# A change to a kernel

A Trainium2 kernel in raw Bass. Each change is traced through the code before it is run; then its result is given, and at the end why.

## The inputs

The reference program's inputs, by name, type and shape:

~~~text
x: float32 [4, 256, 128]
ctx_768: float32 [4, 256, 96]
L0_attn_Wq: float32 [128, 128]
L0_attn_bq: float32 [128]
L0_attn_Wk: float32 [128, 128]
L0_attn_bk: float32 [128]
L0_attn_Wv: float32 [128, 128]
L0_attn_bv: float32 [128]
L0_attn_Wo: float32 [128, 128]
L0_attn_bo: float32 [128]
L0_xattn_Wq: float32 [128, 128]
L0_xattn_bq: float32 [128]
L0_xattn_Wk: float32 [96, 128]
L0_xattn_bk: float32 [128]
L0_xattn_Wv: float32 [96, 128]
L0_xattn_bv: float32 [128]
L0_ffn_Wqkv: float32 [6, 128, 3072]
L0_ffn_q_scale: float32 [6, 64]
L0_ffn_k_scale: float32 [6, 64]
L0_ffn_Wo: float32 [6, 1024, 128]
L0_ffn_ln_g: float32 [6, 128]
L0_ffn_ln_b: float32 [6, 128]
L0_ffn_W1: float32 [6, 128, 682]
L0_ffn_b1: float32 [6, 682]
L0_ffn_W2: float32 [6, 341, 128]
L0_ffn_b2: float32 [6, 128]
~~~

## The kernel

This version passes the check below. Parts that the changes do not touch are left out, as marked.

~~~python
import numpy as np
import concourse.bass as bass
from concourse import mybir
from contextlib import ExitStack
F32 = mybir.dt.float32
BF16 = mybir.dt.bfloat16
ALU = mybir.AluOpType
ACT = mybir.ActivationFunctionType
AX = mybir.AxisListType
P = 128
B, N, D = 4, 256, 128
T = B * N
DC = 96
DEPTH, HEADS, DH, WIN = 6, 16, 64, 32
INNER = HEADS * DH
QKV = 3 * INNER
FF = int(D * 4 * 2 / 3)
FCH = [128, 128, FF - 256]
NT = N // P
CH = 512
HC = CH // DH
SPAN = P + WIN
STW = SPAN + P
GROUPS = [(0, 3), (3, 6), (6, 9), (9, 12), (12, 14), (14, 16)]
NG = len(GROUPS)
VW = DH + 1
NCOL = 8
EPS = 1e-5
RSQRT_STEPS = 12
RSQRT_MAGIC = float(0x5F3759DF)
BIG = -1.0e30
def build(nc, a, out):
    ctx = ExitStack()
    with ctx:
        ctx.enter_context(nc.allow_low_precision(reason="shift of the softmax is rounded to bf16, and used alike in numerator and sum"))
        def sb(name, shape, dt=F32):
            return ctx.enter_context(nc.sbuf_tensor(name, shape, dt))
        def sem(name):
            return ctx.enter_context(nc.semaphore(name))
        wqkv = sb("wqkv", [P, QKV])
        wo = sb("wo", [P, 8, D])
        w1 = sb("w1", [P, 2 * FF])
# ... lines 43 to 73 left out
        qk_b2 = sb("qk_b", [P, 2, 2, 8, N], BF16)
# ... lines 75 to 91 left out
        ps = [ctx.enter_context(nc.psum_tensor(f"ps{i}", [P, 512], F32)) for i in range(8)]
        PF = ps[0:2]
        PA = ps[2:4]
        PO = ps[4:6]
        PB = ps[6:8]
# ... lines 97 to 103 left out
        pa_full = [sem(f"score_bank{i}_full") for i in range(2)]
        pb_full = [sem(f"back_bank{i}_full") for i in range(2)]
        s_rot = sem("rotation_tables_ready")
        s_raw = sem("raw_ready")
        s_sq = sem("squares_ready")
        s_ssq = sem("ssq_ready")
        s_clamp = sem("ssq_clamped")
        s_rn = sem("rnorm_steps")
        s_rmul = sem("rope_products_ready")
        s_radd = sem("rope_sum_ready")
        s_rope = sem("rope_ready")
        s_v = sem("v_ready")
        s_qkt = sem("qk_t_ready")
        s_negm = sem("negm_ready")
        s_negt = sem("negm_t_ready")
        s_probs = sem("probs_ready")
        s_av = sem("values_weighted")
        s_rsum = sem("rsum_ready")
        s_o = sem("o_ready")
        s_oth = sem("o_t_high_ready")
        s_ot = sem("o_t_ready")
        s_wh = {n: sem(f"{n}_high_ready") for n in ("wqkv", "wo", "w1", "w2")}
        s_ws = {n: sem(f"{n}_split") for n in ("wqkv", "wo", "w1", "w2")}
        s_xsh = sem("xs_high_ready")
        s_xss = sem("xs_split")
# ... lines 129 to 138 left out
        s_gate = sem("gate_ready")
        s_value = sem("value_ready")
        s_gelu = sem("gelu_ready")
        s_ffo = sem("feed_forward_output_ready")
        s_hid = sem("hid_ready")
# ... lines 144 to 149 left out
        def at(per_step, s, k):
            if type(s) is tuple:
                layer, b = s
                return layer * (B * per_step) + (b * per_step + k + 1)
            return s * per_step + k + 1
        def plus(s, n):
            if type(s) is tuple:
                layer, b = s
                return (layer + (b + n) // B, (b + n) % B) if (b + n) // B else (layer, b + n)
            return s + n
        def batch(s):
            return s[1] if type(s) is tuple else s % B
        def first(s):
            return type(s) is not tuple and s == 0
        def last_step(s):
            return type(s) is not tuple and s == DEPTH * B - 1
        F_USES, A_USES, B_USES = 10, (11, 10), (6, 5)
        OT = [(1, 0), (0, 0), (1, 1), (0, 1)]
        WO_, MEAN, VAR, RSTD, G01, C2, A01 = (0, 2), (1, 2), (0, 3), (1, 3), (0, 4), (1, 4), (0, 5)
        def chunk_of(slot):
            return (slot // 4, slot % 4) if slot < 8 else ((slot - 8) // 2, 4 + slot % 2)
        ROPE_SLOTS = (4, 5, 7, 8, 10, 11, 13, 14)
        FIRST_TURN = 9
        def chunk_use(slot):
            return slot // 2 if slot < 10 else 6
        def turn_use(n):
            return 5 if n < 2 else 6 + n // 2
        def last_layer(s):
            return type(s) is not tuple and s >= (DEPTH - 1) * B
        def has_next(s):
            return type(s) is tuple or layer_of(s) + 1 < DEPTH
        def layer_of(s):
            return s[0] if type(s) is tuple else s // B
        def rsqrt_guess(dve, dst, src, minus_half, done, count):
            tsc = nc.vector.tensor_scalar
            bits = lambda ap: ap.bitcast(mybir.dt.int32)
            tsc(bits(dst), bits(src), 1, None, ALU.logical_shift_right).then_inc(done, 1)
            tsc(minus_half, src, -0.5, None, ALU.mult).then_inc(done, 1)
            dve.wait_ge(done, count(0))
            tsc(bits(dst), bits(dst), -1.0, RSQRT_MAGIC, ALU.mult, ALU.add).then_inc(done, 1)
        def rsqrt(dve, dst, src, scratch, done, count):
            tt = nc.vector.tensor_tensor
            minus_half, tmp = scratch
            rsqrt_guess(dve, dst, src, minus_half, done, count)
            for n in range(3):
                dve.wait_ge(done, count(3 * n + 2))
                tt(tmp, dst, dst, ALU.mult).then_inc(done, 1)
                dve.wait_ge(done, count(3 * n + 3))
                tt(tmp, tmp, minus_half, ALU.mult).then_inc(done, 1)
                dve.wait_ge(done, count(3 * n + 4))
                nc.vector.scalar_tensor_tensor(out=dst, in0=tmp, scalar=1.5, in1=dst, op0=ALU.add,
                                               op1=ALU.mult).then_inc(done, 1)
# ... lines 202 to 212 left out
        WQ, WK, WV, WOT, XQ, XK, XV, SAME = range(8)
# ... lines 214 to 221 left out
        E_PE = ["q0", "q1", "k0", "k1", "v0", "v1", "s0", "s1", "att0", "att1", "wo0", "wo1", "mean0", "mean1",
                "var0", "var1", "xk0", "xk1", "xv0", "xv1", "xq0", "xq1", "sc0", "sc1", "sc2", "sc3", "tr0", "tr1", "tr2",
                "tr3", "xo0", "xo1", "xo2", "xo3", "mean2", "mean3", "var2", "var3"]
        E_ACT = ["exp0", "exp1", "exp2", "exp3", "att0", "att1", "sq0", "sq1", "soft0", "soft1", "soft2", "soft3",
                 "tr0", "tr1", "tr2", "tr3", "sq2", "sq3"]
        E_DVE = ["neg0", "neg1", "neg2", "neg3", "pos0", "pos1", "pos2", "pos3", "v0", "v1", "q0", "q1", "k0", "k1",
# ... lines 228 to 230 left out
        F_PE = ["mean0", "mean1", "var0", "var1"]
        F_ACT = ["sq0", "sq1"]
        F_DVE = ["sum0", "sum1", "yc0", "yc1", "var0", "var1", "y0", "y1"]
        N_ENTRY_LOADS = 25
        def entry_loads(eng):
            for dst, src in ([(x_nb, a["x_nb"]), (ecols[:, :], a["ecols"])]
                             + [(w_e[i][0:h, :], a[n]) for i, (n, h) in enumerate(
                                 (("wq", P), ("wk", P), ("wv", P), ("wot", P), ("xwq", P), ("xwk", DC), ("xwv", DC), ("same", P)))]
                             + [(vb1, a["bv"].broadcast_to([P, P])), (vb2, a["xbv"].broadcast_to([P, P])),
                                (ctx_t[0:DC, :], a["ctx_t"]), (mean_w[:, :], a["mean_w"]), (ident[:, :], a["ident"])]):
                eng.dma_start(dst, src).then_inc(e_load, 16)
            for dst, src in ((identb[:, :], a["identb"]), (mask_q[:, :, :], a["mask_q"]), (shift_k[:, :], a["shift_k"]),
                             (pick[:, :, :], a["pick"]), (rot_base[:, :, :], a["rot_base"])):
                eng.dma_start(dst, src).then_inc(s_const, 16)
        E_LOADS, C_LOADS = 15 * 16, 5 * 16
        def entry_tensor(pe):
# ... lines 247 to 273 left out
            for g in range(2):
                done(mm(ps[4 + g][:, :], w_e[WOT], half(att, g), start=True, stop=True))
            def norm_sums(src, ready, sq_ready, b0, b1):
                for g in range(2):
                    ready(g)
                    done(mm(ps[b0 + g][:, :], mean_w[:, :], half(src, g), start=True, stop=True))
                for g in range(2):
                    sq_ready(g)
                    done(mm(ps[b1 + g][:, :], mean_w[:, :], half(ysq, g), start=True, stop=True))
# ... lines 283 to 315 left out
            norm_sums(y, lambda g: dve_did(f"y{2 + g}"), lambda g: act_did(f"sq{2 + g}"), 4, 6)
        def entry_scalar(act):
            fn = nc.scalar.activation
            done = lambda ins: ins.then_inc(e_act, 1)
            pe_did = lambda name: act.wait_ge(e_pe, E_PE.index(name) + 1)
            dve_did = lambda name: act.wait_ge(e_dve, E_DVE.index(name) + 1)
            for i in range(4):
                dve_did(f"neg{i}")
# ... lines 324 to 376 left out
            def norm(k, b0, b1):
                for g in range(2):
                    pe_did(f"mean{k + g}")
                    if g == 0:
                        dve_did(f"y{k + 1}")
                    done(tt(half(yc, g), half(y, g), ps[b0 + g][:, :], ALU.subtract))
                for g in range(2):
                    pe_did(f"var{k + g}")
                    done(tsc(half(yvar, g), ps[b1 + g][:, :], EPS, None, ALU.add))
            def entry_rsqrt(k):
                dve_did(f"var{k + 1}")
                start = RSQRT_STEPS * (k // 2)
                rsqrt(dve, yrstd, yvar, (y, ysq), e_rstd, lambda i: start + i + 1)
                dve.wait_ge(e_rstd, start + RSQRT_STEPS)
# ... lines 391 to 431 left out
        def entry_gpsimd(pool):
            nc.gpsimd.memset(warm[:, :], 0.0).then_inc(s_zero, 1)
            nc.gpsimd.memset(gate[:, 2, :], 0.0).then_inc(s_zero, 1)
            nc.gpsimd.memset(value[:, 2, :], 0.0).then_inc(s_zero, 1)
            nc.gpsimd.memset(v[:, :, :, :].rearrange("p a t (h e) -> p (a t h) e", e=VW)[:, :, DH:VW], 1.0).then_inc(s_zero, 1)
        def final_tensor(pe):
            dve_did = lambda name: pe.wait_ge(f_dve, F_DVE.index(name) + 1)
            for g in range(2):
                dve_did(f"sum{g}")
                nc.tensor.matmul(ps[g][:, :], mean_w[:, :], half(y, g), start=True, stop=True).then_inc(f_pe, 1)
            for g in range(2):
                pe.wait_ge(f_act, g + 1)
                nc.tensor.matmul(ps[2 + g][:, :], mean_w[:, :], half(ysq, g), start=True, stop=True).then_inc(f_pe, 1)
        def final_scalar(act):
            for g in range(2):
                act.wait_ge(f_dve, F_DVE.index(f"yc{g}") + 1)
                nc.scalar.activation(half(ysq, g), half(yc, g), ACT.Square).then_inc(f_act, 1)
        def final_vector(dve):
# ... lines 450 to 465 left out
        def final_store(eng):
            for g in range(2):
                eng.wait_ge(f_dve, F_DVE.index(f"y{g}") + 1)
                eng.dma_start(out[:, g * CH:(g + 1) * CH], half(y, g)).then_inc(s_out, 16)
            eng.wait_ge(s_out, 32)
        block = ctx.enter_context(nc.Block())
        def iteration(s, turn, back_a, scores, back_b, shift, finish_a, head, back_slot, proj_slot, finish_slot, back_tail, tail,
                      do_back=True, do_finish=True, do_attend=True, do_proj=True):
            for n in range(4):
                if do_back:
                    back_a(s, n)
                if do_attend:
                    if n == 0:
                        turn(plus(s, 1), 7)
                    else:
                        scores(plus(s, 1), n - 1)
            if do_attend:
                scores(plus(s, 1), 3)
            if do_back:
                back_b(s)
            if do_attend:
                shift(plus(s, 1))
            if do_finish:
                finish_a(plus(s, -1))
            for slot in range(HEADS):
                if do_proj:
                    proj_slot(plus(s, 2), slot)
                if do_attend:
                    head(plus(s, 1), slot)
                if do_proj and slot >= FIRST_TURN:
                    turn(plus(s, 2), slot - FIRST_TURN)
                if do_finish:
                    finish_slot(plus(s, -1), slot)
                if do_back:
                    back_slot(s, slot)
            if do_back:
                back_tail(s)
            if do_attend:
                tail(plus(s, 1))
        def run(fori, turn, back_a, scores, back_b, shift, finish_a, head, back_slot, proj_slot, finish_slot, back_tail, tail):
            stages = (turn, back_a, scores, back_b, shift, finish_a, head, back_slot, proj_slot, finish_slot, back_tail, tail)
            for slot in range(HEADS):
                proj_slot(0, slot)
# ... lines 509 to 524 left out
        PIECE = 1024
        def pieces(name):
            return range(0, whole[name][0].shape[1], PIECE)
        def split_high(eng, name, layer, last_use):
            w, hi, _, loaded = whole[name]
            eng.wait_ge(loaded, layer * 16 + 16)
            last_use()
            for c in pieces(name):
                end = min(c + PIECE, w.shape[1])
                nc.scalar.copy(hi[:, c:end], w[:, c:end]).then_inc(s_wh[name], 1)
        def split_rest(eng, name, layer):
            w, hi, lo, _ = whole[name]
            n = len(pieces(name))
            for k, c in enumerate(pieces(name)):
                end = min(c + PIECE, w.shape[1])
                eng.wait_ge(s_wh[name], layer * n + (k + 1))
                nc.gpsimd.tensor_tensor(lo[:, c:end], w[:, c:end], hi[:, c:end], ALU.subtract).then_inc(s_ws[name], 1)
        def weight_ready(eng, name, layer):
            n = len(pieces(name))
            eng.wait_ge(s_ws[name], layer * n + n)
        def mm3(out_ap, w, x, start, stop):
            for k, (i, j) in enumerate(((0, 0), (0, 1), (1, 0))):
                last = nc.tensor.matmul(out_ap, w[i], x[j], start=start and k == 0, stop=stop and k == 2,
                                        skip_group_check=True)
            return last
        @block.sync
        def _(sp):
            def load(layer, what):
                if what == "wqkv":
                    sp.dma_start(wqkv[:, :], a["wqkv"][layer, :, :]).then_inc(s_wqkv, 16)
                elif what == "qks":
                    sp.dma_start(qk_scale[:, :], a["qk_scale"][layer, :, :].broadcast_to([P, 4 * DH])).then_inc(s_qks, 16)
                elif what == "wo":
                    sp.dma_start(wo[:, :, :], a["wo"][layer, :, :, :].rearrange("c p n -> p c n")).then_inc(s_wo, 16)
                elif what == "w1":
                    sp.dma_start(w1[:, :], a["w1"][layer, :, :]).then_inc(s_w1, 16)
                elif what == "w2":
                    sp.dma_start(w2[:, :, :], a["w2"][layer, :, :, :].rearrange("c p n -> p c n")).then_inc(s_w2, 16)
                elif what == "cols":
                    sp.dma_start(cols[:, :], a["cols"][layer, :, :]).then_inc(s_cols, 16)
                elif what == "b2":
                    sp.dma_start(b2[:, :], a["b2"][layer, :, :]).then_inc(s_b2, 16)
            entry_loads(sp)
            for what in ("wqkv", "qks", "wo", "w1", "w2", "cols", "b2"):
                load(0, what)
            with sp.Fori(0, DEPTH - 1) as layer:
                weight_ready(sp, "wqkv", layer)
                load(layer + 1, "wqkv")
                sp.wait_ge(s_rot, layer + 1)
                load(layer + 1, "qks")
                for what in ("wo", "w1", "w2"):
                    weight_ready(sp, what, layer)
                    load(layer + 1, what)
                sp.wait_ge(s_value, at(3, (layer, B - 1), 2))
                load(layer + 1, "cols")
                sp.wait_ge(s_x2, at(1, (layer, B - 1), 0) + 1)
                load(layer + 1, "b2")
            final_store(sp)
        @block.tensor
        def _(pe):
            mm = nc.tensor.matmul
            def front_bank_read(s, bank, use):
                if use == 0:
                    if not first(s):
                        pe.wait_ge(s_qkt, at(8, s, 6 + bank) - 8)
                elif use in (6, 8, 9):
                    pe.wait_ge(s_qkt, at(8, s, 2 * max(use - 7, 0) + bank))
                else:
                    before = bank + (10 if use == 7 else 2 * (use - 1))
                    if before < 8:
                        pe.wait_ge(s_sq, at(8, s, before))
                    else:
                        pe.wait_ge(s_v, at(4, s, before - 8))
            def proj_slot(s, slot):
                if slot >= 12:
                    return
                b = batch(s)
                t, c = chunk_of(slot)
                if slot == 0:
                    pe.wait_ge(s_xss, B if first(s) else at(1, s, 0))
                    if b == 0:
                        weight_ready(pe, "wqkv", layer_of(s))
                bank, use = slot % 2, chunk_use(slot)
                front_bank_read(s, bank, use)
                mm3(PF[bank][:, :], [xs_s[:, i, b, t * P:(t + 1) * P] for i in range(2)],
                    [wqkv_s[:, i, c * CH:(c + 1) * CH] for i in range(2)], True, True).then_inc(pf_full[bank], 1)
            def turn(s, n):
                t, c = divmod(n, 4)
                bank, use = n % 2, turn_use(n)
                pe.wait_ge(s_rope, at(8, s, n))
                front_bank_read(s, bank, use)
                for j in range(4):
                    last = nc.tensor.transpose(PF[bank][:, j * P:(j + 1) * P],
                                               rope[:, t, c * CH + j * P:c * CH + (j + 1) * P], ident[:, :])
                last.then_inc(pf_full[bank], 1)
            def scores(s, n):
                t, par = divmod(n, 2)
                qk_b = qk_b2[:, batch(s) % 2]
                if n == 0:
                    pe.wait_ge(s_qkt, at(8, s, 7))
                if t == 1:
                    pe.wait_ge(s_negm, at(4, s, par))
                elif not first(s):
                    pe.wait_ge(s_probs, at(HEADS, s, 14 + par) - HEADS)
                mm(PA[par][:, :], identb[:, :], mask_q[:, t, :], start=True, stop=False, skip_group_check=True)
                r = 64 * par
                for hh in range(8):
                    for u in range(4):
                        w = 4 * t + u
                        lo = max(w - 1, 0) * WIN
                        n = (w + 1) * WIN - lo
                        last = mm(PA[par][32 * u:32 * u + 32, hh * 64 + 64 - n:hh * 64 + 64],
                                  qk_b[r:r + 64, 0, hh, w * WIN:(w + 1) * WIN],
                                  qk_b[r:r + 64, 1, hh, lo:lo + n], start=False, stop=(hh == 7 and u == 3),
                                  skip_group_check=True)
                last.then_inc(pa_full[par], 1)
            def shift(s):
                pe.wait_ge(s_negm, at(4, s, 3))
                for t in range(NT):
                    last = nc.tensor.transpose(negt_ps[0:HEADS, t * P:(t + 1) * P], negm[:, t, :], identb[:, :])
                last.then_inc(pa_full[0], 1)
            def head(s, h):
                par, hh = h % 2, h // 2
                r = 64 * par
                qk_t = qk_t2[:, batch(s) % 2]
                bank = PA[par]
                if h < 2:
                    pe.wait_ge(s_negt, at(1, s, 0))
                else:
                    pe.wait_ge(s_probs, at(HEADS, s, h - 2))
                mm(bank[:, 0:STW], pick[:, h, :], shift_k[:, :], start=True, stop=False, skip_group_check=True)
                mm(bank[:, 0:SPAN], qk_t[r:r + 64, 1, hh, 0:P], qk_t[r:r + 64, 0, hh, 0:SPAN],
                   start=False, stop=False, skip_group_check=True)
                mm(bank[:, SPAN:STW], qk_t[r:r + 64, 1, hh, P:N], qk_t[r:r + 64, 0, hh, P:N],
                   start=False, stop=True, skip_group_check=True).then_inc(pa_full[par], 1)
                if h > 0:
                    weigh(s, h - 1)
# ... lines 662 to 677 left out
            def tail(s):
                weigh(s, HEADS - 1)
            def back_a(s, n):
                if n == 0:
                    pe.wait_ge(s_o, at(NG, s, 2))
                elif n == 2:
                    pe.wait_ge(s_o, at(NG, s, NG - 1))
                half, t = divmod(n, 2)
                bank = OT[n][0]
                if n >= 2:
                    pe.wait_ge(s_ot, at(4, s, n - 2))
                elif first(s):
                    pe.wait_ge(s_x2, 1)
                else:
                    pe.wait_ge(s_value, at(3, plus(s, -1), (0, 2)[n]))
                for j in range(4):
                    c = half * 4 + j
                    last = nc.tensor.transpose(PB[bank][:, j * P:(j + 1) * P], o[:, t, c * P:(c + 1) * P], ident[:, :])
                last.then_inc(pb_full[bank], 1)
            def back_b(s):
                pe.wait_ge(s_ot, at(4, s, 3))
                if batch(s) == 0:
                    weight_ready(pe, "wo", layer_of(s))
                for c in range(8):
                    last = mm3(PB[0][:, 0:N], [wo_s[:, i, c, :] for i in range(2)], [o_t[:, i, c, :] for i in range(2)],
                               c == 0, c == 7)
                last.then_inc(pb_full[0], 1)
            def expand(bank, col, c, gate_part):
                m, w0 = FCH[c], gate_part * FF + c * P
                return mm3(PB[bank][0:m, col:col + N], [w1_s[:, i, w0:w0 + m] for i in range(2)],
                           [xg_s[:, i, :] for i in range(2)], True, True)
            def back_slot(s, slot):
                if slot == 1:
                    pe.wait_ge(s_x1, at(1, s, 0))
                    mm(PB[1][:, 0:N], mean_w[:, :], xs_f[:, :], start=True, stop=True).then_inc(pb_full[1], 1)
                elif slot == 4:
                    pe.wait_ge(s_xsq, at(1, s, 0))
                    pe.wait_ge(s_xt, at(1, s, 0))
                    for t in range(NT):
                        last = mm(PB[0][:, t:t + 1], xsq[:, t * P:(t + 1) * P], mean_w[:, 0:1], start=True, stop=True,
                                  skip_group_check=True)
                    last.then_inc(pb_full[0], 1)
                elif slot == 9:
                    pe.wait_ge(s_rstd, at(RSQRT_STEPS, s, RSQRT_STEPS - 1))
                    for t in range(NT):
                        last = mm(PB[1][:, t * P:(t + 1) * P], rstd[:, t:t + 1].broadcast_to([P, P]), ident[:, :],
                                  start=True, stop=True, skip_group_check=True)
                    last.then_inc(pb_full[1], 1)
                elif slot == 13:
                    pe.wait_ge(s_xgs, at(2, s, 1))
                    if not first(s):
                        pe.wait_ge(s_x2, at(1, s, 0))
                    if batch(s) == 0:
                        weight_ready(pe, "w1", layer_of(s))
                    expand(0, 0, 0, 1)
                    expand(0, N, 1, 1).then_inc(pb_full[0], 1)
                elif slot == 14:
                    expand(1, 0, 2, 1)
                    expand(1, N, 2, 0).then_inc(pb_full[1], 1)
                elif slot == 15:
                    pe.wait_ge(s_gate, at(3, s, 1))
                    expand(0, 0, 0, 0)
                    expand(0, N, 1, 0).then_inc(pb_full[0], 1)
            def finish_slot(s, slot):
                if slot == 8:
                    pe.wait_ge(s_hids, at(1, s, 0))
                    if batch(s) == 0:
                        weight_ready(pe, "w2", layer_of(s))
                    if last_step(s):
                        pe.wait_ge(s_value, at(3, s, 2))
                    else:
                        pe.wait_ge(s_var, at(1, plus(s, 1), 0))
                    for c in range(3):
                        m = FCH[c]
                        last = mm3(PB[0][:, 0:N], [w2_s[0:m, i, c, :] for i in range(2)],
                                   [hid_s[0:m, i, c, :] for i in range(2)], c == 0, c == 2)
                    last.then_inc(s_ffo, 1)
            nothing = lambda *_: None
            entry_tensor(pe)
            pe.wait_ge(s_const, C_LOADS)
            pe.wait_ge(s_zero, 4)
            run(pe.Fori, turn, back_a, scores, back_b, shift, nothing, head, back_slot, proj_slot, finish_slot, nothing, tail)
            final_tensor(pe)
        @block.scalar
        def _(act):
            fn = nc.scalar.activation
            def proj_slot(s, slot):
                if slot == 12 and batch(s) == B - 1 and has_next(s):
                    split_high(act, "wqkv", layer_of(s) + 1, lambda: act.wait_ge(pf_full[1], at(F_USES, s, 6)))
                if slot >= 12:
                    return
                t, c = chunk_of(slot)
                bank, use = slot % 2, chunk_use(slot)
                act.wait_ge(pf_full[bank], at(F_USES, s, use))
                if c < 4:
                    n = t * 4 + c
                    if not (first(s) and n < 4):
                        act.wait_ge(s_rmul, at(8, s, n) - 4)
                    nc.scalar.copy(raw[:, c * CH:(c + 1) * CH], PF[bank][:, :]).then_inc(s_raw, 1)
                    if not (first(s) and n < 2):
                        act.wait_ge(s_ssq, at(8, s, n) - 2)
                    fn(sq[:, n % 2, :], PF[bank][:, :], ACT.Square).then_inc(s_sq, 1)
                else:
                    h0 = (c - 4) * HC
                    dst = v[:, batch(s) % 2, t, h0 * VW:(h0 + HC) * VW].rearrange("p (h e) -> p h e", e=VW)[:, :, 0:DH]
                    nc.scalar.copy(dst, PF[bank][:, :].rearrange("p (h e) -> p h e", e=DH)).then_inc(s_v, 1)
            def turn(s, n):
                t, c = divmod(n, 4)
                par = n % 2
                qk_t, qk_b = qk_t2[:, batch(s) % 2], qk_b2[:, batch(s) % 2]
                act.wait_ge(pf_full[par], at(F_USES, s, turn_use(n)))
                src = PF[par][:, :].rearrange("p (j t) -> p j t", j=4)
                j0 = (c % 2) * 4
                nc.scalar.copy(qk_b[:, c // 2, j0:j0 + 4, t * P:(t + 1) * P], src)
                nc.scalar.copy(qk_t[:, c // 2, j0:j0 + 4, t * P:(t + 1) * P], src).then_inc(s_qkt, 1)
            def back_a(s, n):
                half, t = divmod(n, 2)
                bank, use = OT[n]
                act.wait_ge(pb_full[bank], at(B_USES[bank], s, use))
                nc.scalar.copy(o_t[:, 0, half * 4:half * 4 + 4, t * P:(t + 1) * P],
                               PB[bank][:, :].rearrange("p (j t) -> p j t", j=4)).then_inc(s_oth, 1)
            def head(s, h):
                par, hh = h % 2, h // 2
                use = (3 if par == 0 else 2) + hh
                act.wait_ge(pa_full[par], at(A_USES[par], s, use))
                if not (first(s) and h < 4):
                    act.wait_ge(s_av, at(HEADS, s, h) - 4)
                fn(probs[:, h % 4, :], PA[par][:, 0:STW], ACT.Exp).then_inc(s_probs, 1)
            def back_slot(s, slot):
                if slot == 3:
                    act.wait_ge(s_xc, at(1, s, 0))
                    fn(xsq[:, :], xc[:, :], ACT.Square).then_inc(s_xsq, 1)
                elif slot in (14, 15):
                    if batch(s) == 0 and slot == 14:
                        act.wait_ge(s_cols, layer_of(s) * 16 + 16)
                    if slot == 14 and not first(s):
                        act.wait_ge(s_hids, at(1, plus(s, -1), 0))
                    (bank, use), chunks = (G01, (0, 1)) if slot == 14 else (C2, (2,))
                    act.wait_ge(pb_full[bank], at(B_USES[bank], s, use))
                    for c in chunks:
                        m, col = FCH[c], c % 2 * N
                        fn(gate[0:m, c, :], PB[bank][0:m, col:col + N], ACT.Identity, bias=cols[0:m, 5 + c:6 + c]).then_inc(s_gate, 1)
                if slot == 15 and batch(s) == B - 1 and has_next(s):
                    for name, use in (("wo", WO_), ("w1", A01)):
                        split_high(act, name, layer_of(s) + 1,
                                   lambda: act.wait_ge(pb_full[0], at(B_USES[0], s, use[1])))
            def finish_a(s):
                act.wait_ge(s_gate, at(3, s, 2))
                flat = gate[:, :, :].rearrange("p c n -> p (c n)")
                fn(flat, flat, ACT.Gelu).then_inc(s_gelu, 1)
                if not last_step(s):
                    fn(warm[:, :], warm[:, :], ACT.Exp, scale=0.0)
                act.wait_ge(s_hid, at(1, s, 0))
                if not first(s):
                    act.wait_ge(s_ffo, at(1, s, 0) - 1)
                nc.scalar.copy(hid_s[:, 0].rearrange("p c n -> p (c n)"),
                               gate[:, :, :].rearrange("p c n -> p (c n)")).then_inc(s_hidh, 1)
            def finish_slot(s, slot):
                if slot == 10:
                    b = batch(s)
                    if not last_layer(s):
                        act.wait_ge(s_xsa, at(1, plus(s, B), 0))
                        nc.scalar.copy(xs_s[:, 0, b, :], xs_a[:, b, :]).then_inc(s_xsh, 1)
                    if b == B - 1 and has_next(s):
                        split_high(act, "w2", layer_of(s) + 1, lambda: act.wait_ge(s_ffo, at(1, s, 0)))
            nothing = lambda *_: None
            entry_scalar(act)
            for name in ("wqkv", "wo", "w1", "w2"):
                split_high(act, name, 0, lambda: None)
            act.wait_ge(s_xsa, B)
            for b in range(B):
                nc.scalar.copy(xs_s[:, 0, b, :], xs_a[:, b, :]).then_inc(s_xsh, 1)
            run(act.Fori, turn, back_a, nothing, nothing, nothing, finish_a, head, back_slot, proj_slot, finish_slot, nothing, nothing)
            final_scalar(act)
        @block.vector
        def _(dve):
            tt, tsc = nc.vector.tensor_tensor, nc.vector.tensor_scalar
            def combine(s, n):
                t, c = divmod(n, 4)
                ch = rope[:, t, c * CH:(c + 1) * CH]
                dve.wait_ge(s_rmul, at(8, s, n))
                tt(ch, ch, rope_b[:, c * CH:(c + 1) * CH], ALU.add).then_inc(s_radd, 1)
            def normalise(s, n):
                t, c = divmod(n, 4)
                if c == 0:
                    dve.wait_ge(s_rn, at(2 * RSQRT_STEPS, s, RSQRT_STEPS * (t + 1) - 1))
                dve.wait_ge(s_radd, at(8, s, n))
                ch3 = rope[:, t, c * CH:(c + 1) * CH].rearrange("p (h e) -> p h e", e=DH)
                tt(ch3, ch3, rnorm[:, t, c * HC:(c + 1) * HC].unsqueeze(2).broadcast_to([P, HC, DH]),
                   ALU.mult).then_inc(s_rope, 1)
            def proj_slot(s, slot):
                if slot == 0 and batch(s) == 0:
                    dve.wait_ge(s_qks, layer_of(s) * 16 + 16)
                    if not first(s):
                        dve.wait_ge(s_rmul, at(8, s, 0) - 1)
                    tt(rot[:, :, :], rot_base[:, :, :], qk_scale[:, :].unsqueeze(1).broadcast_to([P, NT, 4 * DH]),
                       ALU.mult).then_inc(s_rot, 1)
                if slot < 8:
                    n = slot
                    t, c = divmod(n, 4)
                    dve.wait_ge(s_sq, at(8, s, n))
                    nc.vector.tensor_reduce(ssq[:, t, c * HC:(c + 1) * HC], sq[:, n % 2, :].rearrange("p (h e) -> p h e", e=DH),
                                            AX.X, ALU.add).then_inc(s_ssq, 1)
                if slot in (3, 9):
                    t = slot // 8
                    dve.wait_ge(s_ssq, at(8, s, 4 * t + 3))
                    tsc(ssq_c[:, t, :], ssq[:, t, :], 1e-24, None, ALU.max).then_inc(s_clamp, 1)
                    dve.wait_ge(s_clamp, at(2, s, t))
                    if not first(s):
                        dve.wait_ge(s_rope, at(8, s, 4 * t + 3) - 8)
                    rsqrt(dve, rnorm[:, t, :], ssq_c[:, t, :], (minus_half_ssq[:, t, :], rn_tmp[:, :]), s_rn,
                          lambda i: at(2 * RSQRT_STEPS, s, RSQRT_STEPS * t + i))
                if slot in ROPE_SLOTS:
                    n = ROPE_SLOTS.index(slot)
                    combine(s, n)
                    normalise(s, n)
            def back_a(s, n):
                half, t = divmod(n, 2)
                bank = OT[n][0]
                out_cols = slice(half * 4, half * 4 + 4), slice(t * P, (t + 1) * P)
                dve.wait_ge(s_oth, at(4, s, n))
                tt(o_t[:, 1, out_cols[0], out_cols[1]], PB[bank][:, :].rearrange("p (j t) -> p j t", j=4),
                   o_t[:, 0, out_cols[0], out_cols[1]], ALU.subtract).then_inc(s_ot, 1)
            def scores(s, n):
                t, par = divmod(n, 2)
                dve.wait_ge(pa_full[par], at(A_USES[par], s, t))
                nc.vector.tensor_reduce(negm[:, t, :].rearrange("p (h two) -> p two h", two=2)[:, par, :],
                                        PA[par][:, :].rearrange("p (h k) -> p h k", h=8), AX.X, ALU.max,
                                        negate=True).then_inc(s_negm, 1)
            def shift(s):
                dve.wait_ge(pa_full[0], at(A_USES[0], s, 2))
                nc.vector.tensor_copy(shift_k[0:HEADS, 0:SPAN], negt_ps[0:HEADS, 0:SPAN])
                nc.vector.tensor_copy(shift_k[0:HEADS, SPAN:STW], negt_ps[0:HEADS, P:N]).then_inc(s_negt, 1)
            def evacuate(s, g):
                lo, hi = GROUPS[g]
                n = hi - lo
                dve.wait_ge(s_av, at(HEADS, s, hi - 1))
                src = PO[g % 2][:, 0:NT * n * VW].rearrange("p (t h e) -> p t h e", t=NT, e=VW)
                nc.vector.reciprocal(rsum[:, :, lo:hi], src[:, :, :, DH]).then_inc(s_rsum, 1)
                dve.wait_ge(s_rsum, at(NG, s, g))
                tt(o[:, :, lo * DH:hi * DH].rearrange("p t (h e) -> p t h e", e=DH), src[:, :, :, 0:DH],
                   rsum[:, :, lo:hi].unsqueeze(3).broadcast_to([P, NT, n, DH]), ALU.mult).then_inc(s_o, 1)
            def head(s, h):
                for g, (lo, hi) in enumerate(GROUPS[:-1]):
                    if h == hi + 1:
                        evacuate(s, g)
            def tail(s):
                evacuate(s, NG - 1)
            def shifted(dst, bank, b, op):
                op(dst[0:64, :], bank[0:64, 0:N], x_t[0:64, b, :])
                return op(dst[64:P, 1:N], bank[64:P, 0:N - 1], x_t[64:P, b, 0:N - 1])
            def back_b(s):
                b = batch(s)
                dve.wait_ge(pb_full[0], at(B_USES[0], s, WO_[1]))
                shifted(xs_f, PB[0], b, lambda d, p, x: tt(d, p, x, ALU.add)).then_inc(s_x1, 1)
            def back_slot(s, slot):
# ... lines 934 to 937 left out
                if slot == 2:
                    dve.wait_ge(pb_full[1], at(B_USES[1], s, MEAN[1]))
                    tt(xc[:, :], xs_f[:, :], PB[1][:, 0:N], ALU.subtract).then_inc(s_xc, 1)
                elif slot == 6:
                    dve.wait_ge(pb_full[0], at(B_USES[0], s, VAR[1]))
                    tsc(var[:, :], PB[0][:, 0:NT], EPS, None, ALU.add).then_inc(s_var, 1)
                    dve.wait_ge(s_var, at(1, s, 0))
                    if not first(s):
                        dve.wait_ge(pb_full[1], at(B_USES[1], s, RSTD[1]) - B_USES[1])
                    rsqrt(dve, rstd[:, :], var[:, :], (minus_half_var[:, :], rstd_tmp[:, :]), s_rstd,
                          lambda i: at(RSQRT_STEPS, s, i))
                elif slot == 11:
                    dve.wait_ge(pb_full[1], at(B_USES[1], s, RSTD[1]))
                    tt(xc[:, :], xc[:, :], PB[1][:, 0:N], ALU.mult).then_inc(s_xn, 1)
                    dve.wait_ge(s_xn, at(1, s, 0))
                    if b == 0:
                        dve.wait_ge(s_cols, layer_of(s) * 16 + 16)
                    tsc(xc[:, :], xc[:, :], cols[:, 0:1], cols[:, 1:2], ALU.mult, ALU.add).then_inc(s_xg, 1)
                    dve.wait_ge(s_xg, at(1, s, 0))
                    nc.vector.tensor_copy(xg_s[:, 0, :], xc[:, :]).then_inc(s_xgs, 1)
                    dve.wait_ge(s_xgs, at(2, s, 0))
                    tt(xg_s[:, 1, :], xc[:, :], xg_s[:, 0, :], ALU.subtract).then_inc(s_xgs, 1)
                elif slot == 15:
                    values(s, C2, (2,))
            def back_tail(s):
                values(s, A01, (0, 1))
            def values(s, where, chunks):
                bank, use = where
                dve.wait_ge(pb_full[bank], at(B_USES[bank], s, use))
                if where == C2:
                    dve.wait_ge(s_gate, at(3, s, 2))
                    if not first(s):
                        dve.wait_ge(s_hid, at(1, plus(s, -1), 0))
                for c in chunks:
                    m, col = FCH[c], N if c else 0
                    tsc(value[0:m, c, :], PB[bank][0:m, col:col + N], cols[0:m, 2 + c:3 + c], None, ALU.add).then_inc(s_value, 1)
            def finish_slot(s, slot):
                if slot == 9:
                    b = batch(s)
                    dve.wait_ge(s_ffo, at(1, s, 0))
                    if b == 0:
                        dve.wait_ge(s_b2, layer_of(s) * 16 + 16)
                    add = lambda d, p, x, bias: nc.vector.scalar_tensor_tensor(out=d, in0=p, scalar=bias, in1=x,
                                                                              op0=ALU.add, op1=ALU.add)
                    if not last_layer(s):
                        add(xs_a[0:64, b, :], PB[0][0:64, 0:N], x_t[0:64, b, :], b2[0:64, :])
                        add(xs_a[64:P, b, 1:N], PB[0][64:P, 0:N - 1], x_t[64:P, b, 0:N - 1], b2[64:P, :]).then_inc(s_xsa, 1)
                        dve.wait_ge(s_xsa, at(1, plus(s, B), 0))
                    add(x_t[:, b, :], PB[0][:, 0:N], x_t[:, b, :], b2[:, :]).then_inc(s_x2, 1)
            nothing = lambda *_: None
# ... lines 988 to 992 left out
        def _(pool):
            tt = nc.gpsimd.tensor_tensor
            def products(s, t, c):
                n = t * 4 + c
                kind = c // 2
                if n == 0 and batch(s) == 0:
                    pool.wait_ge(s_rot, layer_of(s) + 1)
                pool.wait_ge(s_raw, at(8, s, n))
                if not first(s):
                    pool.wait_ge(pf_full[n % 2], at(F_USES, s, turn_use(n)) - F_USES)
                ch = slice(c * CH, (c + 1) * CH)
                if not (first(s) and n < 4):
# ... lines 1005 to 1013 left out
                tt(b3[:, :, hf:DH], x3[:, :, 0:hf], tb[:, :, hf:DH].broadcast_to([P, HC, hf]), ALU.mult).then_inc(s_rmul, 1)
            def proj_slot(s, slot):
                if 1 <= slot < 9:
                    products(s, *divmod(slot - 1, 4))
                if slot == 13 and batch(s) == B - 1 and has_next(s):
                    split_rest(pool, "wqkv", layer_of(s) + 1)
            def back_slot(s, slot):
                if slot == 15 and batch(s) == B - 1 and has_next(s):
                    for name in ("wo", "w1"):
                        split_rest(pool, name, layer_of(s) + 1)
            def finish_a(s):
                pool.wait_ge(s_gelu, at(1, s, 0))
                pool.wait_ge(s_value, at(3, s, 2))
                tt(gate[:, :, :], gate[:, :, :], value[:, :, :], ALU.mult).then_inc(s_hid, 1)
                pool.wait_ge(s_hidh, at(1, s, 0))
                tt(hid_s[:, 1], gate[:, :, :], hid_s[:, 0], ALU.subtract).then_inc(s_hids, 1)
            def finish_slot(s, slot):
                if slot == 12:
                    b = batch(s)
                    if not last_layer(s):
                        pool.wait_ge(s_xsh, at(1, plus(s, B), 0))
                        tt(xs_s[:, 1, b, :], xs_a[:, b, :], xs_s[:, 0, b, :], ALU.subtract).then_inc(s_xss, 1)
                    if b == B - 1 and has_next(s):
                        split_rest(pool, "w2", layer_of(s) + 1)
            nothing = lambda *_: None
            entry_gpsimd(pool)
            for name in ("wqkv", "wo", "w1", "w2"):
                split_rest(pool, name, 0)
            for b in range(B):
# ... lines 1043 to 1046 left out
def tables():
# ... lines 1048 to 1062 left out
    later = np.tile(win, (4, 1))
    start = later.copy()
    start[0:WIN, 0:WIN] = BIG
    mask_q = np.stack([np.tile(start, (1, 8)), np.tile(later, (1, 8))], 1).astype(bf)
# ... lines 1067 to 1087 left out
def kernel(**inputs):
# ... lines 1089 to 1092 left out
    A, X, L = "L0_attn_", "L0_xattn_", "L0_ffn_"
# ... lines 1094 to 1115 left out
    for name, x in arrays.items():
        x = np.ascontiguousarray(x)
        data[f"in_{name}"] = x
        aps[name] = nc.dram_tensor(f"in_{name}", x.shape, mybir.dt.from_np(x.dtype), kind="ExternalInput").ap()
    out = nc.dram_tensor("out_t", (D, T), F32, kind="ExternalOutput").ap()
# ... lines 1121 to 1124 left out
~~~

## The check

Each version is built for the chip and then run in the instruction-level simulator with its race detector on. The run must end, and the outputs must be finite and agree with the reference within bounds. A version can fail by a data race, a semaphore race, a deadlock, NaN or inf, wrong values, a read of memory that it has not written, or a refusal by the build. The simulator fills memory that was never written with NaN and refuses most reads of bytes that still belong to an earlier tile.

## Change 1, to the kernel above

~~~diff
--- before.py
+++ after.py
@@ -113,6 +113,7 @@
         s_radd = sem("rope_sum_ready")
         s_rope = sem("rope_ready")
         s_v = sem("v_ready")
+        s_qkb = sem("qk_b_ready")
         s_qkt = sem("qk_t_ready")
         s_negm = sem("negm_ready")
         s_negt = sem("negm_t_ready")
@@ -163,9 +164,9 @@
             return type(s) is not tuple and s == 0
         def last_step(s):
             return type(s) is not tuple and s == DEPTH * B - 1
-        F_USES, A_USES, B_USES = 10, (11, 10), (6, 5)
-        OT = [(1, 0), (0, 0), (1, 1), (0, 1)]
-        WO_, MEAN, VAR, RSTD, G01, C2, A01 = (0, 2), (1, 2), (0, 3), (1, 3), (0, 4), (1, 4), (0, 5)
+        F_USES, A_USES, B_USES = 10, (11, 10), (5, 6)
+        OT = [(0, 0), (1, 0), (0, 1), (1, 1)]
+        WO_, MEAN, VAR, RSTD, G01, C2, A01 = (0, 2), (1, 2), (0, 3), (1, 3), (1, 4), (0, 4), (1, 5)
         def chunk_of(slot):
             return (slot // 4, slot % 4) if slot < 8 else ((slot - 8) // 2, 4 + slot % 2)
         ROPE_SLOTS = (4, 5, 7, 8, 10, 11, 13, 14)
@@ -472,13 +473,12 @@
         def iteration(s, turn, back_a, scores, back_b, shift, finish_a, head, back_slot, proj_slot, finish_slot, back_tail, tail,
                       do_back=True, do_finish=True, do_attend=True, do_proj=True):
             for n in range(4):
+                if do_attend and n == 0:
+                    turn(plus(s, 1), 7)
                 if do_back:
                     back_a(s, n)
-                if do_attend:
-                    if n == 0:
-                        turn(plus(s, 1), 7)
-                    else:
-                        scores(plus(s, 1), n - 1)
+                if do_attend and n > 0:
+                    scores(plus(s, 1), n - 1)
             if do_attend:
                 scores(plus(s, 1), 3)
             if do_back:
@@ -488,10 +488,12 @@
             if do_finish:
                 finish_a(plus(s, -1))
             for slot in range(HEADS):
-                if do_proj:
+                if do_proj and slot < FIRST_TURN:
                     proj_slot(plus(s, 2), slot)
                 if do_attend:
                     head(plus(s, 1), slot)
+                if do_proj and slot >= FIRST_TURN:
+                    proj_slot(plus(s, 2), slot)
                 if do_proj and slot >= FIRST_TURN:
                     turn(plus(s, 2), slot - FIRST_TURN)
                 if do_finish:
@@ -576,6 +578,7 @@
                     weight_ready(sp, what, layer)
                     load(layer + 1, what)
                 sp.wait_ge(s_value, at(3, (layer, B - 1), 2))
+                sp.wait_ge(s_gate, at(3, (layer, B - 1), 2))
                 load(layer + 1, "cols")
                 sp.wait_ge(s_x2, at(1, (layer, B - 1), 0) + 1)
                 load(layer + 1, "b2")
@@ -621,7 +624,7 @@
                 t, par = divmod(n, 2)
                 qk_b = qk_b2[:, batch(s) % 2]
                 if n == 0:
-                    pe.wait_ge(s_qkt, at(8, s, 7))
+                    pe.wait_ge(s_qkb, at(8, s, 7))
                 if t == 1:
                     pe.wait_ge(s_negm, at(4, s, par))
                 elif not first(s):
@@ -648,6 +651,8 @@
                 r = 64 * par
                 qk_t = qk_t2[:, batch(s) % 2]
                 bank = PA[par]
+                if h == 0:
+                    pe.wait_ge(s_qkt, at(8, s, 7))
                 if h < 2:
                     pe.wait_ge(s_negt, at(1, s, 0))
                 else:
@@ -690,6 +695,8 @@
                     pe.wait_ge(s_x2, 1)
                 else:
                     pe.wait_ge(s_value, at(3, plus(s, -1), (0, 2)[n]))
+                    if n == 0:
+                        pe.wait_ge(s_gate, at(3, plus(s, -1), 2))
                 for j in range(4):
                     c = half * 4 + j
                     last = nc.tensor.transpose(PB[bank][:, j * P:(j + 1) * P], o[:, t, c * P:(c + 1) * P], ident[:, :])
@@ -725,26 +732,27 @@
                     last.then_inc(pb_full[1], 1)
                 elif slot == 13:
                     pe.wait_ge(s_xgs, at(2, s, 1))
+                    if batch(s) == 0:
+                        weight_ready(pe, "w1", layer_of(s))
+                    expand(1, 0, 0, 1)
+                    expand(1, N, 1, 1).then_inc(pb_full[1], 1)
+                elif slot == 14:
                     if not first(s):
                         pe.wait_ge(s_x2, at(1, s, 0))
-                    if batch(s) == 0:
-                        weight_ready(pe, "w1", layer_of(s))
-                    expand(0, 0, 0, 1)
-                    expand(0, N, 1, 1).then_inc(pb_full[0], 1)
-                elif slot == 14:
-                    expand(1, 0, 2, 1)
-                    expand(1, N, 2, 0).then_inc(pb_full[1], 1)
+                    expand(0, 0, 2, 1)
+                    expand(0, N, 2, 0).then_inc(pb_full[0], 1)
                 elif slot == 15:
                     pe.wait_ge(s_gate, at(3, s, 1))
-                    expand(0, 0, 0, 0)
-                    expand(0, N, 1, 0).then_inc(pb_full[0], 1)
+                    expand(1, 0, 0, 0)
+                    expand(1, N, 1, 0).then_inc(pb_full[1], 1)
             def finish_slot(s, slot):
                 if slot == 8:
                     pe.wait_ge(s_hids, at(1, s, 0))
                     if batch(s) == 0:
                         weight_ready(pe, "w2", layer_of(s))
                     if last_step(s):
-                        pe.wait_ge(s_value, at(3, s, 2))
+                        pe.wait_ge(s_value, at(3, s, 0))
+                        pe.wait_ge(s_gate, at(3, s, 2))
                     else:
                         pe.wait_ge(s_var, at(1, plus(s, 1), 0))
                     for c in range(3):
@@ -788,7 +796,7 @@
                 act.wait_ge(pf_full[par], at(F_USES, s, turn_use(n)))
                 src = PF[par][:, :].rearrange("p (j t) -> p j t", j=4)
                 j0 = (c % 2) * 4
-                nc.scalar.copy(qk_b[:, c // 2, j0:j0 + 4, t * P:(t + 1) * P], src)
+                nc.scalar.copy(qk_b[:, c // 2, j0:j0 + 4, t * P:(t + 1) * P], src).then_inc(s_qkb, 1)
                 nc.scalar.copy(qk_t[:, c // 2, j0:j0 + 4, t * P:(t + 1) * P], src).then_inc(s_qkt, 1)
             def back_a(s, n):
                 half, t = divmod(n, 2)
@@ -818,9 +826,9 @@
                         m, col = FCH[c], c % 2 * N
                         fn(gate[0:m, c, :], PB[bank][0:m, col:col + N], ACT.Identity, bias=cols[0:m, 5 + c:6 + c]).then_inc(s_gate, 1)
                 if slot == 15 and batch(s) == B - 1 and has_next(s):
-                    for name, use in (("wo", WO_), ("w1", A01)):
+                    for name, (bank, use) in (("wo", WO_), ("w1", A01)):
                         split_high(act, name, layer_of(s) + 1,
-                                   lambda: act.wait_ge(pb_full[0], at(B_USES[0], s, use[1])))
+                                   lambda: act.wait_ge(pb_full[bank], at(B_USES[bank], s, use)))
             def finish_a(s):
                 act.wait_ge(s_gate, at(3, s, 2))
                 flat = gate[:, :, :].rearrange("p c n -> p (c n)")
@@ -833,7 +841,7 @@
                 nc.scalar.copy(hid_s[:, 0].rearrange("p c n -> p (c n)"),
                                gate[:, :, :].rearrange("p c n -> p (c n)")).then_inc(s_hidh, 1)
             def finish_slot(s, slot):
-                if slot == 10:
+                if slot == 13:
                     b = batch(s)
                     if not last_layer(s):
                         act.wait_ge(s_xsa, at(1, plus(s, B), 0))
@@ -946,7 +954,7 @@
                         dve.wait_ge(pb_full[1], at(B_USES[1], s, RSTD[1]) - B_USES[1])
                     rsqrt(dve, rstd[:, :], var[:, :], (minus_half_var[:, :], rstd_tmp[:, :]), s_rstd,
                           lambda i: at(RSQRT_STEPS, s, i))
-                elif slot == 11:
+                elif slot == 10:
                     dve.wait_ge(pb_full[1], at(B_USES[1], s, RSTD[1]))
                     tt(xc[:, :], xc[:, :], PB[1][:, 0:N], ALU.mult).then_inc(s_xn, 1)
                     dve.wait_ge(s_xn, at(1, s, 0))
@@ -964,15 +972,13 @@
             def values(s, where, chunks):
                 bank, use = where
                 dve.wait_ge(pb_full[bank], at(B_USES[bank], s, use))
-                if where == C2:
-                    dve.wait_ge(s_gate, at(3, s, 2))
-                    if not first(s):
-                        dve.wait_ge(s_hid, at(1, plus(s, -1), 0))
+                if where == C2 and not first(s):
+                    dve.wait_ge(s_hid, at(1, plus(s, -1), 0))
                 for c in chunks:
                     m, col = FCH[c], N if c else 0
                     tsc(value[0:m, c, :], PB[bank][0:m, col:col + N], cols[0:m, 2 + c:3 + c], None, ALU.add).then_inc(s_value, 1)
             def finish_slot(s, slot):
-                if slot == 9:
+                if slot == 12:
                     b = batch(s)
                     dve.wait_ge(s_ffo, at(1, s, 0))
                     if b == 0:
@@ -1028,7 +1034,7 @@
                 pool.wait_ge(s_hidh, at(1, s, 0))
                 tt(hid_s[:, 1], gate[:, :, :], hid_s[:, 0], ALU.subtract).then_inc(s_hids, 1)
             def finish_slot(s, slot):
-                if slot == 12:
+                if slot == 13:
                     b = batch(s)
                     if not last_layer(s):
                         pool.wait_ge(s_xsh, at(1, plus(s, B), 0))
~~~

### Trace

1. The diff, hunk by hunk.
- New semaphore `s_qkb`.
- `B_USES` becomes (5, 6); `OT` and the use table swap PB[0] and PB[1] for back_a, G01, C2 and A01.
- `iteration`: `turn(plus(s, 1), 7)` moves ahead of `back_a(s, 0)`; from slot 9, `proj_slot` comes after `head`.
- Sync: an extra `s_gate` wait before the `cols` load.
- PE scores waits on `s_qkb`; PE head 0 gains a wait on `s_qkt`.
- PE back_a n=0 gains an `s_gate` wait. Slots 13 and 15 write PB[1], slot 14 writes PB[0], and the `s_x2` wait moves to slot 14. The `last_step` waits change.
- ACT turn: the first copy increments `s_qkb`. The split loop takes its bank from the tuple. ACT finish_slot moves 10 to 13.
- DVE: back_slot 11 to 10, `s_gate` wait removed from C2, finish_slot 9 to 12. Pool finish_slot 12 to 13.

2. Use counts. PB[0] increments of `pb_full[0]`: back_a n=0 (use 0), n=2 (1), back_b (2), slot 4 (3), slot 14 (4), five in all. PB[1]: n=1 (0), n=3 (1), slot 1 (2), slot 9 (3), slot 13 (4), slot 15 (5), six in all. `finish_slot` 8 writes PB[0] but increments `s_ffo`. WO_ (0,2), MEAN (1,2), VAR (0,3), RSTD (1,3), G01 (1,4), C2 (0,4), A01 (1,5) all match. For s=0 the A01 wait is 6; for s=1, 12; for s=23, 144. Each equals the increments issued by then.

3. Columns. Slot 13 puts gate chunks 0 and 1 at PB[1] columns 0 and N; ACT reads `c % 2 * N`, so 0 and N. Slot 14 puts gate chunk 2 at PB[0] column 0 and value chunk 2 at N; ACT reads 0, DVE reads N. Slot 15 puts value 0 and 1 at 0 and N of PB[1]; DVE reads 0 and N. N is 256, so each pair fills exactly 512 fp32, one bank.

4. Reuse of PB[0] through a step.
- back_a(s,0) overwrites C2 of s-1. Its readers are ACT gate 2 (`s_gate` index 2) and DVE value 2, the first increment of `s_value` (index 0). The waits are `(0, 2)[0]` on `s_value` and the new `s_gate` wait. Both readers are covered; for s=1 they are 1 and 3.
- n=2 waits `s_ot` of n=0. back_b waits `s_ot` index 3.
- Slot 4 follows `s_x1` (PE waited at slot 1) and `s_xt`.
- finish_slot 8 waits `s_var`, so VAR has been read. At the last step the previous use is C2 of s, closed by `s_value` index 0 and `s_gate` index 2.
- Slot 14 overwrites the feed-forward output of s-1. `s_x2` at s+1 is one entry increment plus s finishes, so DVE has read it. For s=0 no finish precedes it, and slot 13's `s_xgs` wait puts VAR's reader behind.

5. Reuse of PB[1]. n=1 waits `s_value` index 2 of s-1, the last A01 read. n=3 waits `s_ot` of n=1. MEAN follows back_b's `s_ot` index 3. RSTD waits `s_rstd`, later than the DVE read of MEAN. Slot 13 waits `s_xgs` index 1, which follows `s_xn`, the reader of RSTD. Slot 15 waits `s_gate` index 1, ACT's reads of G01. No PE write meets an open reader here.

6. Does the removed `s_gate` wait in `values` leave something uncovered? It used to make `s_value` imply the gate reads. The users of that implication were PE back_a and the `cols` load; each now waits `s_gate` itself, and so does the last-step finish, which now follows C2 on PB[0]. finish_slot 8 on other steps follows PE's own back_a wait. `value` is still guarded by `s_hid` from the second step. The first write of `value` comes after the pool memset because PE waited `s_zero` 4 and DVE waits `pb_full`.

7. The other effect: ACT reads PB[0] columns 0:N for gate 2 while DVE may read N:2N, both released by the same `pb_full[0]` value. The Trainium skill's PSUM page says two engines on one bank and quadrant collide, reads against reads included, and may return wrong data on the chip. Under the stated check, the accesses are two reads of disjoint columns, with no write, so the contents and values do not depend on their order. Whether the detector counts read against read as a bank conflict is not shown. This remains the principal exposure.

8. `s_qkb`. ACT increments it eight times per step, for n=0..7, so at(8, s, 7) is met only after all eight qk_b copies. scores reads only `qk_b`. head reads `qk_t`, and head 0 waits `s_qkt` index 7, before both `qk_t` matmuls; later heads follow on the same queue. PF[1] reuse still goes through `s_qkt`, the later copy on strict-FIFO ACT.

9. Turn 7 first. PE waits `s_rope` 7, produced by DVE at slot 14 of the previous iteration, and `s_qkt` index 5 for PF[1]. Neither depends on back_a of this iteration. ACT uses the same order. No cycle forms.

10. Head before proj from slot 9. PE head 9 needs probs 7; ACT head 9 then proj 9 matches PE. DVE evacuates at h=4, 7, 10, 13, 15; at 10 it needs `s_av` 8, issued in PE head 9, behind no DVE slot later than 6 (finish_slot 8 waits `s_var`). Turns 4, 5, 6 at PE slots 13, 14, 15 need rope slots 10, 11, 13. DVE slot 13 evacuates with PE head 12, before turn 4 at PE slot 13. DVE slot 15 needs `s_av` 13 from PE head 14; PE turn 5 there needs DVE slot 11. Acyclic.

11. Moved finish and back slots. DVE slot 10 needs RSTD from PE slot 9, which needs `s_rstd` from DVE slot 6. DVE slot 12 needs `s_ffo` from PE slot 8; PE slot 14 needs DVE slot 12. ACT slot 13 needs `s_xsa` from DVE slot 12; pool slot 13 needs ACT slot 13, and pool's earlier wqkv split at slot 13 needs ACT slot 12. For the next iteration, proj of s+3 needs `s_xss` s+4: B initial plus finishes 0..s-1, complete at slot 13 of iteration s. The batch overwritten was projected three iterations earlier.

12. Splits. The lambda is called inside `split_high`, so `bank, use` are current: pb_full[0] use 2 for `wo`, pb_full[1] use 5 for `w1`. The Trainium skill says matmuls complete in program order, so slot 15's increment covers slot 14's reads of `w1_s`. The same holds for `xg_s`, which DVE overwrites after waiting A01 of the prior step. `cols` has ACT and DVE readers, and sync now waits for both.

13. Left out and partly relevant: `run`, `weigh`, back_slot's opening lines; nothing is concluded from them. Weighing: no write is left unordered, no count is off and no wait cycle appears. The riskiest new access is the unordered pair of reads on PB[0]; as data it is closed because nothing writes the bank until back_a's `s_gate` and `s_value` waits, though a read-against-read bank check would turn the result to B. The forecast is a pass, with that reserve.

Verdict before the run: it passes the check (chance of passing: 68 in 100).

### Result

The version failed with a data race.

~~~text
PsumBankConflict: PSUM bank conflict (core 0): Activation READ(ps6) and the earlier DVE READ(ps6) both use PSUM bank 6, partitions 0-31, and nothing orders them: the earlier instruction is DVE instruction #289 and engine Activation is only synchronized with DVE instructions through #284.
Prior Instruction I-6617 : DVE TensorScalarPtr wait:S[back_bank0_full]>=5 out=[dt.float32@value_set+512:[[768, 85], [1, 256]]] in=[dt.float32@ps6_set+256:[[512, 85], [1, 256]], dt.float32@cols_set+4:[[8, 85], [1, 1]]] op0=AluOpType.add reverse0=False op1=AluOpType.bypass reverse1=False apply_transpose=False is_tensor_scalar_addr=False is_scalar_tensor_tensor=False is_tensor_tensor_scan=False negate_second_output=False  update:S[value_ready]++1
Current Instruction I-4735 : ACT Activation wait:S[back_bank0_full]>=5 out=[dt.float32@gate_set+512:[[768, 85], [1, 256]]] in=[dt.float32@ps6_set:[[512, 85], [1, 256]], dt.float32@cols_set+7:[[8, 85], [1, 1]], 1, 0] func=ActivationFunctionType.Identity  update:S[gate_ready]++1
~~~

## Trying a fix

Step 7 found it: Activation's gate read and DVE's `TensorScalarPtr` read of ps6 (`PB[0]`) both wait only `back_bank0_full` >= 5. Dropping the `s_gate` wait for `C2` in `values` removed their order; restoring it makes DVE follow ACT's last gate read.

~~~diff
--- before.py
+++ after.py
@@ -973,4 +973,6 @@
                 bank, use = where
                 dve.wait_ge(pb_full[bank], at(B_USES[bank], s, use))
+                if where == C2:
+                    dve.wait_ge(s_gate, at(3, s, 2))
                 if where == C2 and not first(s):
                     dve.wait_ge(s_hid, at(1, plus(s, -1), 0))
~~~

DVE reads value chunk 2 only after all three gate reads of step s, a count of 3s + 3. ACT's third gate read needs PE slot 14 and ACT's own head and turn of slot 15, none of which waits for DVE's `C2` or a later DVE instruction, so no cycle forms. The `PB[1]` readers are already split by PE's slot 15 wait. The remaining risk is a fault elsewhere that this first stop hid, among the moved slots or left-out lines; it looks small. Chance of passing: 88 in 100.

The patched version passed the check.

The pass confirms that the restored `s_gate` wait removes the reported conflict, with no deadlock; the patched version was not run on a chip. It cures the fault. It takes back the removal of that wait and gives up the overlap of DVE's chunk 2 read with ACT's gate reads. Making ACT's chunk 2 read wait for `s_value` index 0 is another place, untested. No run tested the change's other hunks one by one.

## Why change 1 failed

The Trainium skill's PSUM page gives the deciding rule: ScalarE and VectorE reads of one bank and quadrant collide even at disjoint columns, raise `PSUM_COLLISION` and mostly return wrong data. Before the change, `dve.wait_ge(s_gate, at(3, s, 2))` held DVE back until ACT's chunk 2 read had completed. A chip would be harmed whenever the reads overlap (not run).

The trace in hindsight. Step 7 reached the exact pair and kept it as the principal exposure, but argued that it was harmless under the check. It stated the PSUM page's rule, reads against reads included, yet rested on "two reads of disjoint columns, with no write, so the contents and values do not depend on their order". That assumes a collision matters only through stored contents. On the page's account the returned data itself is damaged. The run reports a bank conflict between two reads as a data race, so the detector does not require a write.

Step 13 repeated the error: "as data it is closed because nothing writes the bank until back_a's" waits. Those waits protect the next writer and order nothing between the two readers.

Step 6 traced the later users of the old `s_gate` wait and the writes of `value`. The wait's own job, keeping DVE off the bank while ACT reads it, is the "other effect" that step 7 then took up and did not count as decisive. The passing kernel printed both parts: `(bank, use), chunks = ... (C2, (2,))` on ACT, and `if where == C2:` followed by the `s_gate` wait on DVE.

The use counts of step 2 and the columns of step 3 hold. Together they already give the pair: one count of `pb_full[0]`, one bank, two reading engines.

To carry over. When a change removes a wait between any two of TensorE, ScalarE and VectorE that access one PSUM bank, check that something else orders their accesses, reads against reads included, in each shared 32-partition quadrant. Disjoint columns and the absence of a write do not make them safe.
